# A change to a kernel

A Trainium2 kernel in raw Bass. Each change is traced through the code before it is run; then its result is given, and at the end why.

## The inputs

The reference program's inputs, by name, type and shape:

~~~text
x: float32 [2, 512, 128]
ctx_1024: float32 [2, 77, 128]
L0_attn_Wq: float32 [128, 128]
L0_attn_bq: float32 [128]
L0_attn_Wk: float32 [128, 128]
L0_attn_bk: float32 [128]
L0_attn_Wv: float32 [128, 128]
L0_attn_bv: float32 [128]
L0_xattn_Wq: float32 [128, 128]
L0_xattn_bq: float32 [128]
L0_xattn_Wk: float32 [128, 128]
L0_xattn_bk: float32 [128]
L0_xattn_Wv: float32 [128, 128]
L0_xattn_bv: float32 [128]
L0_ffn_Ws: float32 [128, 8]
L0_ffn_bs: float32 [8]
L0_ffn_W1: float32 [8, 128, 512]
L0_ffn_b1: float32 [8, 512]
L0_ffn_W2: float32 [8, 512, 128]
L0_ffn_b2: float32 [8, 128]
L1_attn_w_q: float32 [16, 64, 128]
L1_attn_w_k: float32 [16, 64, 128]
L1_attn_w_v: float32 [16, 64, 128]
L1_attn_w_o: float32 [128, 1024]
L1_xattn_Wq: float32 [128, 128]
L1_xattn_bq: float32 [128]
L1_xattn_Wk: float32 [128, 128]
L1_xattn_bk: float32 [128]
L1_xattn_Wv: float32 [128, 128]
L1_xattn_bv: float32 [128]
L1_xattn_Wo: float32 [128, 128]
L1_xattn_bo: float32 [128]
L1_ffn_Wr: float32 [8, 128]
L1_ffn_Wg: float32 [8, 512, 128]
L1_ffn_Wu: float32 [8, 512, 128]
L1_ffn_Wd: float32 [8, 128, 512]
~~~

## The kernel

This version passes the check below. Parts that the changes do not touch are left out, as marked.

~~~python
import concourse.bass as bass
from concourse import mybir
from contextlib import ExitStack
B, S, D, P = 2, 512, 128, 128
TB = S // P
NT = B * TB
NC = 77
E, F, FC = 8, 512, 4
H, DH = 16, 64
NP = H // 2
HX, DX = 16, 8
CAP = B * S // E
EPS = 1e-5
NEG = -1.0e30
GONE = -3.0e38
# ... lines 16 to 19 left out
        self.base, self.n = 0, 0
    def up(self):
        self.n += 1
        return 1
    def now(self):
        return self.base + self.n
    def loop(self, i, start, steps):
        self.base, self.n = start + i * steps, 0
    def at(self, value):
        self.base, self.n = value, 0
def decoder(nc, x_in, ctx_in, a0_wq, a0_bq, a0_wk, a0_bk, a0_wv, a0_bv, x0_wq, x0_bq, x0_wk, x0_bk, x0_wv,
# ... lines 31 to 33 left out
    ALU, ACT, X = mybir.AluOpType, mybir.ActivationFunctionType, mybir.AxisListType.X
    with ExitStack() as held:
        def sb(name, shape, dt=f32):
            return held.enter_context(nc.sbuf_tensor(name, shape, dt))
        def semaphore(name):
            return held.enter_context(nc.semaphore(name))
        ps = held.enter_context(nc.psum_tensor("ps", [P, 8, 512], f32))
        def tiles(bank, width=P):
            return ps[:, bank, 0:TB * width].rearrange("p (t n) -> p t n", n=width)
        def part(memory, at, *shape):
            size = 1
            for n in shape:
                size *= n
            names = " ".join("abcd"[:len(shape)])
            sizes = dict(zip("abcd", shape))
            return memory[:, at:at + size].rearrange(f"p ({names}) -> p {names}", **sizes)
# ... lines 50 to 65 left out
        fT_ps = semaphore("fT_ps")
        x_sum = semaphore("x_sum")
        stored = semaphore("stored")
        pool_step = semaphore("pool_step")
        constants = semaphore("constants")
        var_ready = semaphore("var_ready")
        rstd_ready = semaphore("rstd_ready")
        rinv_ready = semaphore("rinv_ready")
        pr_ready = semaphore("pr_ready")
# ... lines 75 to 103 left out
        kvc_ps = semaphore("kvc_ps")
        s_ps = semaphore("s_ps")
        ex_ready = semaphore("ex_ready")
# ... lines 107 to 114 left out
        dve_step = semaphore("dve_step")
        xn_ready = semaphore("xn_ready")
# ... lines 117 to 138 left out
        cat_ready = semaphore("cat_ready")
        top_step = semaphore("top_step")
# ... lines 141 to 147 stand in the diff
        ex0_ready = semaphore("ex0_ready")
        qx_ready = semaphore("qx_ready")
# ... lines 150 to 156 left out
        k2_ready = semaphore("k2_ready")
        ptc_ready = semaphore("ptc_ready")
# ... lines 159 to 165 stand in the diff
        probT_ps = semaphore("probT_ps")
        gather_ps = semaphore("gather_ps")
# ... lines 168 to 172 left out
        pt_ps = semaphore("pt_ps")
# ... lines 174 to 176 left out
        gu_ps = semaphore("gu_ps")
        half_ps = semaphore("half_ps")
# ... lines 179 to 184 stand in the diff
        ones = sb("ones", [P, P])
        ones16 = sb("ones16", [P, P], bf16)
        before16 = sb("before16", [P, P], bf16)
        later16 = sb("later16", [P, P], bf16)
        later_t16 = sb("later_t16", [P, P], bf16)
# ... lines 190 to 196 stand in the diff
        zeros16 = sb("zeros16", [P, 512], bf16)
        x = sb("x", [P, NT, D])
        xn = sb("xn", [P, NT, D])
        xnT = sb("xnT", [P, B * S])
# ... lines 201 to 205 left out
        NV = 6 + E * FC
# ... lines 207 to 212 left out
        def bias(name, k=0):
            return vec[:, VEC[name] + k:VEC[name] + k + 1]
        def bias_row(name, width=P, at=0):
            return row[0:1, ROW[name] + at:ROW[name] + at + width]
# ... lines 217 to 241 left out
        prob = sb("prob", [P, NT, E])
        rred = sb("rred", [P, 3, NT])
        probT = sb("probT", [P, B * S])
        hits = sb("hits", [P, B * S], bf16)
# ... lines 246 to 254 left out
        slot = sb("slot", [P, NT, E])
        sel_mem = sb("sel_mem", [P, 4 * B * S])
# ... lines 257 to 264 stand in the diff
        y = [sb(f"y{q}", [CAP, D]) for q in range(2)]
        wn = [sb(f"wn{q}", [P, 3, D]) for q in range(2)]
        wT = [sb(f"wT{q}", [P, 3, P]) for q in range(2)]
        q2 = [sb(f"q2_{q}", [P, S]) for q in range(2)]
        k2 = [sb(f"k2_{q}", [P, S]) for q in range(2)]
        v2 = [sb(f"v2_{q}", [P, TB, P]) for q in range(2)]
# ... lines 271 to 277 stand in the diff
        wo_sb = sb("wo_sb", [P, NP, P])
        woT = sb("woT", [P, NP, P])
        w_x1 = sb("w_x1", [P, 4, D])
        w_x1T = sb("w_x1T", [P, 4, D])
        kc = sb("kc", [P, B, NC])
        kh = sb("kh", [P, B, HX, NC])
        vh = sb("vh", [NC, B, HX, DX + 1])
        qc = sb("qc", [P, S])
# ... lines 286 to 288 left out
        dif = [part(ex_mem, q * TB * 2 * NC, TB, 2, NC) for q in range(2)]
        pk = [part(ex_mem, (2 + q) * TB * 2 * NC, TB, 2, NC) for q in range(2)]
        pkT = [part(sel_mem, half * 2 * S, 4, P)[0:NC] for half in range(2)]
        cx = part(sel_mem, 4 * S, B * HX // 2, TB, 2 * (DX + 1))
        cinv = sb("cinv", [P, HX // 2, TB, 2])
        cn = part(sel_mem, 4 * B * S - S, TB, D)
        cnT = hid_mem[:, 0:S]
# ... lines 296 to 302 stand in the diff
        gr = [sb(f"gr{s}", [P, S]) for s in range(2)]
        hg = [cat_mem[:, (14 + s) * S:(15 + s) * S] for s in range(2)]
        SCALE0 = float(D) ** -0.5
        SCALEX = float(DX) ** -0.5
# ... lines 307 to 311 left out
        def _(sp):
            for b in range(B):
                sp.dma_start(x[:, b * TB:(b + 1) * TB, :], x_in[b].rearrange("(t p) d -> p t d", p=P)).then_inc(in_tokens[b], 16)
                if b == 0:
# ... lines 316 to 324 left out
                    sp.dma_start(row[0:1, ROW["b2"]:ROW["b2"] + E * D], f0_b2.rearrange("(a e) d -> a (e d)", a=1)).then_inc(in_row, 16)
# ... lines 326 to 333 left out
            def load_f0(e, q):
                sp.dma_start(w1[q][:, :], f0_w1[e, :, :]).then_inc(in_f0[q], 16)
                sp.dma_start(w2[q][:, :, :], f0_w2[e, :, :].rearrange("(c p) d -> p c d", p=P)).then_inc(in_f0[q], 16)
# ... lines 337 to 363 left out
            for b in range(B):
                with sp.Fori(0, E // 2 - 1) as i:
                    for q in range(2):
                        sp.wait_ge(fT_ps, 3 * (E * b + 2 * i + q + 1))
                        load_f1(2 * i + q + 2, q)
                for q in range(2 if b + 1 < B else 0):
                    sp.wait_ge(fT_ps, 3 * (E * b + E - 1 + q))
# ... lines 371 to 377 left out
        def _(pool):
            own = Count()
            def keep_where(m, pattern, base, channel, fill, op=ALU.is_ge):
                pool.affine_select(out=m, in_=m, compare_op=op, fill=fill, base=base, pattern=pattern,
                                            channel_multiplier=channel).then_inc(pool_step, own.up())
                pool.wait_ge(pool_step, own.now())
            for m, value in ((minus_half, -0.5), (ident, 0.0), (ones, 1.0), (ones16, 1.0), (before16, 1.0),
# ... lines 385 to 391 stand in the diff
                              allow_small_or_imprecise_dtypes=True).then_inc(pool_step, own.up())
            pool.iota(row_id[:, :], pattern=[[0, 1]], base=0, channel_multiplier=1).then_inc(pool_step, own.up())
            pool.wait_ge(pool_step, own.now())
            keep_where(ident[:, :], [[-1, P]], 0, 1, 1.0, ALU.not_equal)
            pool.tensor_copy(ident16[:, :], ident[:, :]).then_inc(pool_step, own.up())
            pool.wait_ge(pool_step, own.now())
            keep_where(before16[:, :], [[1, P]], -1, -1, 0.0)
            keep_where(later16[:, :], [[1, P]], 0, -1, NEG)
            keep_where(later_t16[:, :], [[-1, P]], 0, 1, NEG)
            by_e = same_e16[:, :].rearrange("p (e j) -> p e j", e=E)
# ... lines 402 to 410 stand in the diff
                pool.wait_ge(var_ready, n + 1)
                pool.tensor_tensor(rstd[:, t], var_eps[:, t], minus_half[:, t], ALU.pow)\
# ... lines 413 to 422 stand in the diff
                pool.wait_ge(top8_ready, n + 1)
                if not isinstance(n, int) or n >= 2:
                    pool.wait_ge(exc_ready, n - 1)
                pool.tensor_tensor(dif[q][:, :, :, :], sc[q][:, :, :, :],
                                   top[q][:, :, :, 0:1].to_broadcast([P, TB, 2, NC]), ALU.subtract)\
# ... lines 428 to 438 left out
            def pair(g, k, q):
                divide(TB * g, 0)
                if not isinstance(k, int) or k >= 1:
                    gone(k - 1, 1 - q)
                divide(TB * g + 1, 1)
                if not isinstance(k, int) or k >= 1:
# ... lines 445 to 448 left out
            with pool.Fori(0, NP) as g:
                for c in range(TB):
                    divide(TB * g + c, c)
            for c in range(TB):
# ... lines 453 to 458 stand in the diff
                    pair(NP + 2 + 2 * i + k, 1 + 2 * i + k, 1 - k)
            pair(B * NP - 2, NP - 3, 1)
            pair(B * NP - 1, NP - 2, 0)
            for n in (NP - 2, NP - 1):
                gone(n, n % 2)
                pick(n, n % 2)
                shift(n + 1, 1 - n % 2)
# ... lines 466 to 471 stand in the diff
                    gone(n, q)
                    pick(n, q)
# ... lines 474 to 481 left out
        def _(dve):
# ... lines 483 to 494 left out
            def norm_apply(n):
                b = NORMS[n][1]
                dve.wait_ge(rstd_ready, n + 1)
                for t in range(b * TB, (b + 1) * TB):
                    dve.tensor_scalar(xn[:, t, :], x[:, t, :], mean_var[:, t, 0:1], rstd[:, t:t + 1],
                                      ALU.subtract, ALU.mult).then_inc(xn_ready, 1)
# ... lines 501 to 505 left out
            dve.wait_ge(constants, 1)
# ... lines 507 to 516 left out
            dve.tensor_reduce(wmax[0:3, 6:7], ps[0:3, 1, 0:P], X, ALU.max).then_inc(wmax_ready, 1)
            dve.wait_ge(wmax_ps, 1)
            dve.tensor_scalar(wstep[:, 0:3], ps[:, 1, P:P + 3], 2.0 / 256.0, None, ALU.mult).then_inc(dve_step, own.up())
            dve.wait_ge(dve_step, own.now())
            dve.reciprocal(wmax[:, 0:3], wstep[:, 0:3]).then_inc(dve_step, own.up())
            dve.wait_ge(dve_step, own.now())
            for k in range(3):
                dve.tensor_scalar(w_x0q[:, k, :], w_x0[:, k, :], wmax[:, k:k + 1], ROUND,
                                          ALU.mult, ALU.add).then_inc(dve_step, own.up())
            dve.wait_ge(dve_step, own.now())
            for k in range(3):
                dve.tensor_scalar(w_x0q[:, k, :], w_x0q[:, k, :], -ROUND, wstep[:, k:k + 1],
                                  ALU.add, ALU.mult).then_inc(w_x0q_ready, 1)
# ... lines 530 to 533 left out
            dve.tensor_scalar(kx[:, :, :], ps[:, 3, 0:B * NC].rearrange("p (b n) -> p b n", b=B),
                                      bias("x0_bk"), None, ALU.add).then_inc(dve_step, own.up())
            dve.tensor_copy(vx[:, :, :], ps[0:NC, 0, 0:B * D].rearrange("p (b n) -> p b n", b=B))\
               .then_inc(kvx_ready, 1)
            def a0_scores_max(b):
                for i in range(TB):
                    dve.wait_ge(s0_ps, TB * b + i + 1)
                    dve.tensor_reduce(mx4[:, b, i:i + 1], ps[:, i, 0:S - P * i], X, ALU.max).then_inc(dve_step, own.up())
                dve.wait_ge(dve_step, own.now())
                dve.tensor_reduce(mx4[:, b, 4:5], mx4[:, b, 0:TB], X, ALU.max).then_inc(mx_ready, 1)
                dve.wait_ge(mxT_ps, b + 1)
                dve.tensor_reduce(one_row[0:1, b:b + 1], ps[0:1, 4, 0:P], X, ALU.max).then_inc(dve_step, own.up())
# ... lines 546 to 550 left out
            def a0_finish(b):
                dve.wait_ge(sum_ps, b + 1)
                dve.tensor_reduce(sums[:, b, 4:5], ps[:, 4, 2 * P:2 * P + TB], X, ALU.add).then_inc(dve_step, own.up())
                dve.wait_ge(dve_step, own.now())
                dve.reciprocal(inv_sum[:, b:b + 1], sums[:, b, 4:5]).then_inc(dve_step, own.up())
# ... lines 556 to 558 left out
                dve.scalar_tensor_tensor(x[:, t, :], tiles(5 + b), inv_sum[:, b:b + 1], x[:, t, :],
                                                  ALU.mult, ALU.add).then_inc(dve_step, own.up())
# ... lines 561 to 571 left out
            for b in range(B):
                dve.wait_ge(sx_ps, b + 1)
                dve.tensor_reduce(xred[:, 0, :], tiles(2 + b, NC), X, ALU.max).then_inc(dve_step, own.up())
# ... lines 575 to 578 left out
                dve.tensor_reduce(xred[:, 1, :], px[:, :, :], X, ALU.add).then_inc(dve_step, own.up())
                dve.wait_ge(dve_step, own.now())
                dve.reciprocal(xred[:, 2, :], xred[:, 1, :]).then_inc(dve_step, own.up())
                dve.wait_ge(dve_step, own.now())
                dve.wait_ge(ox_ps, b + 1)
                for j in range(TB):
                    t = b * TB + j
                    dve.scalar_tensor_tensor(x[:, t, :], tiles(2 + b)[:, j, :], xred[:, 2, j:j + 1],
                                                     x[:, t, :], ALU.mult, ALU.add).then_inc(dve_step, own.up())
# ... lines 588 to 593 left out
            dve.tensor_reduce(rred[:, 0, :], lgv, X, ALU.max).then_inc(dve_step, own.up())
            dve.wait_ge(dve_step, own.now())
            dve.tensor_tensor(lg[:, :, :], lgv, wide(rred[:, 0, :]), ALU.subtract).then_inc(lg_ready, 1)
            dve.wait_ge(elg_ready, 1)
            dve.tensor_reduce(rred[:, 1, :], lg[:, :, :], X, ALU.add).then_inc(dve_step, own.up())
            dve.wait_ge(dve_step, own.now())
            dve.reciprocal(rred[:, 2, :], rred[:, 1, :]).then_inc(dve_step, own.up())
            dve.wait_ge(dve_step, own.now())
            dve.tensor_tensor(prob[:, :, :], lg[:, :, :], wide(rred[:, 2, :]), ALU.mult).then_inc(dve_step, own.up())
# ... lines 603 to 610 left out
            for k, shift in enumerate(SHIFTS):
                dve.tensor_scalar(hits[:, :], probT[:, :], trial[:, 0:1].bitcast(f32), None,
                                           ALU.is_ge, ALU.add, accum_out=count[:, k:k + 1]).then_inc(dve_step, own.up())
# ... lines 614 to 618 left out
                dve.tensor_scalar(digit[:, 0:1], ps[:, 7, 64:65], each, -float(2 ** shift),
                                           ALU.mult, ALU.add).then_inc(dve_step, own.up())
# ... lines 621 to 632 left out
            dve.tensor_tensor(picks[:, 0, 0:NT, :], prob[:, :, :], lv, ALU.is_gt).then_inc(picks_ready, 1)
            dve.tensor_tensor(picks[:, 1, 0:NT, :], prob[:, :, :], lv, ALU.is_equal).then_inc(picks_ready, 1)
# ... lines 635 to 639 left out
            dve.tensor_tensor(slot_eq[:, :, :], ranks[:, 1, 0:NT, :], total, ALU.add).then_inc(dve_step, own.up())
            dve.wait_ge(dve_step, own.now())
            dve.scalar_tensor_tensor(slot_eq[:, :, :], slot_eq[:, :, :], -FAR, picks[:, 1, 0:NT, :],
                                             ALU.add, ALU.mult).then_inc(dve_step, own.up())
            dve.scalar_tensor_tensor(slot[:, :, :], ranks[:, 0, 0:NT, :], -FAR, picks[:, 0, 0:NT, :],
                                              ALU.add, ALU.mult).then_inc(dve_step, own.up())
            dve.wait_ge(dve_step, own.now())
            dve.scalar_tensor_tensor(slot[:, :, :], slot[:, :, :], FAR, slot_eq[:, :, :],
                                              ALU.add, ALU.add).then_inc(dve_step, own.up())
# ... lines 649 to 676 left out
            for b in range(B):
                t = slice(b * TB, (b + 1) * TB)
                dve.tensor_tensor(x[:, t, :], x[:, t, :], tiles(6 + b), ALU.add).then_inc(dve_step, own.up())
# ... lines 680 to 682 left out
            dve.wait_ge(kvc_ps, 1)
            dve.tensor_scalar(kc[:, :, :], ps[:, 1, 0:B * NC].rearrange("p (b n) -> p b n", b=B),
                                       bias("x1_bk"), None, ALU.add).then_inc(dve_step, own.up())
            dve.wait_ge(dve_step, own.now())
# ... lines 687 to 692 stand in the diff
                   .then_inc(kvh_ready, 1)
            def row_max(u, c):
                s, n = c % 2, (c + 1) * P
                dve.wait_ge(s_ps, u + 1)
                dve.tensor_reduce(nmax[:, s, :], ps[:, 2 * s:2 * s + 2, 0:n], X, ALU.max, negate=True)\
                   .then_inc(nmax_ready, 1)
            def row_inv(u, c):
                s = c % 2
                dve.wait_ge(ex_ready, 2 * u + 2)
                dve.reciprocal(rinv[:, s, :], rsum[:, s, :]).then_inc(rinv_ready, 1)
            def evac_q(g, q):
                dve.wait_ge(q_ps, g + 1)
                dve.tensor_scalar(q2[q][:, :], ps[:, 7, :], float(DH) ** -0.5, None, ALU.mult)\
                   .then_inc(q_ready, 1)
            def evac_v(g, q):
# ... lines 708 to 713 left out
            def eight(n, q, r):
                if r == 0:
                    dve.wait_ge(half_ready, 2 * n + 2)
                    if not isinstance(n, int) or n >= 2:
# ... lines 718 to 724 left out
            def remove(q, r):
                src = sc[q] if r == 0 else wk[q]
                for k, (t, h) in enumerate(GROUPS):
# ... lines 728 to 730 left out
                    dve.match_replace(wk[q][:, t, h, :], top[q][:, t, h, 8 * r:8 * r + 8],
                                      src[:, t, h, :], GONE).then_inc(top_step, 1)
# ... lines 733 to 767 left out
            def add_attention(b):
                dve.wait_ge(wo_ps, b + 1)
                t = slice(b * TB, (b + 1) * TB)
                dve.tensor_tensor(x[:, t, :], x[:, t, :], tiles(7), ALU.add).then_inc(wo_used, 1)
# ... lines 772 to 778 left out
            def context_norm(b):
                dve.wait_ge(cx_ready, (b + 1) * NP + 1)
                part = cx[:, b * NP:(b + 1) * NP, :, :].rearrange("p n t (h d) -> p n t h d", h=2)
                for t in range(TB):
                    dve.reciprocal(cinv[:, :, t, :], part[:, :, t, :, DX]).then_inc(dve_step, own.up())
                dve.wait_ge(dve_step, own.now())
                for t in range(TB):
                    dve.tensor_tensor(cn[:, t, :].rearrange("p (n h d) -> p n h d", h=2, d=DX),
                                      part[:, :, t, :, 0:DX],
                                      cinv[:, :, t, :].unsqueeze(3).to_broadcast([P, NP, 2, DX]),
# ... lines 789 to 794 stand in the diff
                norm_stats(10 + b)
            def gates(b, bank):
                bt = slice(b * TB, (b + 1) * TB)
                lgb, pb, cb = lg[:, bt, :], prob[:, bt, :], comb[:, bt, :]
                wide_b = lambda a: a.unsqueeze(2).to_broadcast([P, TB, E])
                lgv = ps[:, bank, 0:TB * E].rearrange("p (t e) -> p t e", e=E)
                dve.wait_ge(lg_ps, 2 + b)
                dve.tensor_reduce(rred[:, 0, bt], lgv, X, ALU.max).then_inc(dve_step, own.up())
                dve.wait_ge(dve_step, own.now())
                dve.tensor_tensor(lgb, lgv, wide_b(rred[:, 0, bt]), ALU.subtract).then_inc(lg_ready, 1)
                dve.wait_ge(elg_ready, 2 + b)
                dve.tensor_reduce(rred[:, 1, bt], lgb, X, ALU.add).then_inc(dve_step, own.up())
                dve.wait_ge(dve_step, own.now())
                dve.reciprocal(rred[:, 2, bt], rred[:, 1, bt]).then_inc(dve_step, own.up())
                dve.wait_ge(dve_step, own.now())
# ... lines 810 to 840 stand in the diff
                dve.wait_ge(dve_step, own.now())
            def gate(j, s):
                dve.wait_ge(gr_ready, j + 1)
                dve.tensor_tensor(hg[s][:, :], gr[s][:, :], ps[:, 2 * s + 1, :], ALU.mult)\
                   .then_inc(hg_ready, 1)
            def combine(m, q, b):
                dve.wait_ge(d_ps, m + 1)
                if not isinstance(m, int) or m >= 1:
                    dve.wait_ge(x_sum, TB * m)
                for t in range(TB):
# ... lines 851 to 872 stand in the diff
            for c in range(2):
                row_max(c, c)
            row_inv(0, 0)
            pair(0, 0)
            with dve.Fori(0, NP // 2 - 1) as i:
# ... lines 878 to 880 left out
            pair(NP, 0, middle=bridge)
            pair(NP + 1, 1, k=0)
            with dve.Fori(0, 2) as i:
# ... lines 884 to 891 left out
            top32(NP - 1, (3,))
            evac_cx(NP - 2, 6)
# ... lines 894 to 906 stand in the diff
                    expert1(2 * i + q, q, 0, n=NP + 1 + 2 * i + q)
            expert1(E - 2, 0, 0, n=2 * NP - 1)
            expert1(E - 1, 1, 0)
            evac_cx(2 * NP - 1, 4)
            context_norm(1)
# ... lines 912 to 925 stand in the diff
            def norm_T(n):
                b = NORMS[n][1]
                act.wait_ge(xnT_ps, n + 1)
                act.activation(xnT[:, b * S:(b + 1) * S], ps[:, NORM_BANK[n], :], ACT.Copy)\
                   .then_inc(xnT_ready, 1)
            for b in range(B):
# ... lines 932 to 934 left out
                act.activation(qT[:, b * S:(b + 1) * S], ps[:, 5, :], ACT.Identity, bias=bias("a0_bq"))\
# ... lines 936 to 998 left out
            def evac_w(g, q):
                act.wait_ge(wT_ps, g + 1)
                act.activation(wT[q][:, :, :], ps[:, 7, 0:3 * P].rearrange("p (k n) -> p k n", k=3), ACT.Copy)\
                   .then_inc(wT_ready, 1)
            def evac_k(g, q):
                act.wait_ge(k_ps, g + 1)
                act.activation(k2[q][:, :], ps[:, 7, :], ACT.Copy)\
                   .then_inc(k2_ready, 1)
# ... lines 1007 to 1017 stand in the diff
                act.wait_ge(pt_ps, u + 1)
                act.activation(prT[s][:, :, 0:n], ps[:, 4:6, 0:n], ACT.Copy)\
                   .then_inc(ptc_ready, 1)
            def scores(n, q, half, bank):
                act.wait_ge(half_ps, 2 * n + half + 1)
                if not isinstance(n, int) or n >= 2:
                    act.wait_ge(gone_ready, n - 1)
                    act.wait_ge(dif_ready, n - 1)
                act.activation(sc[q][:, 2 * half:2 * half + 2, :, :].rearrange("p t h n -> p (t h n)"),
                               ps[:, bank, 0:4 * NC], ACT.Copy).then_inc(half_ready, 1)
# ... lines 1028 to 1033 left out
            def weights_T(n, half, bank):
                act.wait_ge(pkT_ps, 2 * n + half + 1)
                if not isinstance(n, int) or n >= 1:
                    act.wait_ge(cx_ps, n)
                act.activation(pkT[half][:, :, :], tiles(bank)[0:NC], ACT.Copy).then_inc(pkT_ready, 1)
            def pair(g, q, weights=True, last=False, k=None, middle=None):
                some = k is not None and not (isinstance(k, int) and k == 0)
                for c in range(TB):
                    u = TB * g + c
                    if not last and c == 1:
# ... lines 1044 to 1053 stand in the diff
                    if k is not None and c < 2:
                        scores(k + 1, q, c, 7)
                    if k is not None and c == 3:
# ... lines 1057 to 1063 left out
            with act.Fori(0, NP // 2 - 1) as i:
# ... lines 1065 to 1070 left out
            act.activation(qc[:, :], ps[:, 7, :], ACT.Identity, bias=bias("x1_bq")).then_inc(qc_ready, 1)
# ... lines 1072 to 1084 left out
            act.activation(qc[:, :], ps[:, 7, :], ACT.Identity, bias=bias("x1_bq")).then_inc(qc_ready, 1)
# ... lines 1086 to 1091 left out
            def evac_cn(b):
                act.wait_ge(cnT_ps, b + 1)
                act.activation(cnT[:, :], ps[:, 4, :], ACT.Copy).then_inc(cnT_ready, 1)
            def gates(b):
                act.wait_ge(lg_ready, 2 + b)
                act.activation(lg[:, b * TB:(b + 1) * TB, :], lg[:, b * TB:(b + 1) * TB, :], ACT.Exp)\
                   .then_inc(elg_ready, 1)
            def relu(j, s):
                act.wait_ge(gu_ps, j + 1)
# ... lines 1101 to 1111 stand in the diff
                            scores(n + 1, q, jj, 4)
                        if jj >= 2:
# ... lines 1114 to 1141 stand in the diff
            expert1(2 * E - 1, 1, last=True)
        @block.tensor
        def _(pe):
            def mm(dst, lhsT, rhs, start=True, stop=True, shared=False):
                return pe.matmul(dst, lhsT, rhs, start=start, stop=stop, skip_group_check=shared)
            def later(e, n):
                return not isinstance(e, int) or e >= n
            def norm_T(n):
                b = NORMS[n][1]
                pe.wait_ge(xn_ready, TB * (n + 1))
# ... lines 1152 to 1158 left out
            def tile(a, t):
                return a[:, t * P:(t + 1) * P]
            pe.wait_ge(constants, 1)
            pe.wait_ge(in_vec, 16 * 7)
            pe.transpose(ps[:, 0, 0:NV], vec_rows[:, :], ident[0:NV, 0:NV]).then_inc(vec_ps, 1)
# ... lines 1164 to 1168 left out
            pe.transpose(ps[0:3, 1, 0:P], wmax[:, 0:3], ident[:, :]).then_inc(wmaxT_ps, 1)
            pe.wait_ge(wmax_ready, 4)
            mm(ps[:, 1, P:P + 3], wmax[0:3, 6:7].to_broadcast([3, P]), ident[0:3, 0:3]).then_inc(wmax_ps, 1)
# ... lines 1172 to 1197 left out
            for b in range(B):
# ... lines 1199 to 1207 left out
                pe.transpose(ps[0:1, 4, 0:P], mx4[:, b, 4:5], ident[:, :]).then_inc(mxT_ps, 1)
                pe.wait_ge(mx1_ready, b + 1)
                mm(ps[:, 4, P:P + 1], ones[0:1, :], one_row[0:1, 2 + b:3 + b]).then_inc(nmax_ps, 1)
                pe.wait_ge(ex0_ready, TB * (b + 1))
                mm(ps[:, 4, 2 * P:2 * P + TB], ones[:, :], sums[:, b, 0:TB]).then_inc(sum_ps, 1)
# ... lines 1213 to 1254 left out
            pe.transpose(ps[:, 7, 0:P], trial[:, 0:1].bitcast(f32).to_broadcast([P, P]), ident[:, :]).then_inc(least_ps, 1)
# ... lines 1256 to 1271 left out
            def expert0(e, q):
# ... lines 1273 to 1292 left out
                if later(e, 1):
                    pe.wait_ge(h_ready, FC * e)
# ... lines 1295 to 1297 left out
                pe.wait_ge(h_ready, FC * (e + 1))
                for c in range(FC):
                    mm(ps[:, 5, 0:D], hid[q][:, c, :], w2[q][:, c, :], start=c == 0, stop=False)
                mm(ps[:, 5, 0:D], ones[0:1, :], row[0:1, bass.ds(ROW["b2"] + D * e, D)], start=False).then_inc(y_ps, 1)
# ... lines 1302 to 1313 left out
            for p in range(NP):
                last = pe.transpose(tiles(2 + p // TB)[:, p % TB, :], wo_sb[:, p, :], ident[:, :])
            last.then_inc(woT_ps, 1)
            pe.wait_ge(in_wr, 16)
            pe.transpose(ps[:, 5, 0:E], wr[:, :], ident[0:E, 0:E]).then_inc(wrT_ps, 1)
            pe.wait_ge(x1T_ready, 1)
            mm(ps[:, 1, 0:B * NC], w_x1T[:, 1, :], ctxT[:, :, :])
            pe.wait_ge(woT_ready, 2)
            for b in range(B):
# ... lines 1323 to 1329 stand in the diff
                if later(g, 1):
                    pe.wait_ge(v2_ready, g)
                pe.wait_ge(in_a1[q], 24 * (g - q) + 48)
                for k in range(3):
                    last = pe.transpose(tiles(7)[:, k, :], wn[q][:, k, :], ident[:, :])
                last.then_inc(wT_ps, 1)
# ... lines 1336 to 1346 left out
            def scores(g, q, c):
# ... lines 1348 to 1353 left out
                for h in range(2):
                    r = slice(DH * h, DH * (h + 1))
# ... lines 1356 to 1359 left out
            def turn(u, c):
                s = c % 2
                pe.wait_ge(pr_ready, u + 1)
                if later(u, 1):
# ... lines 1364 to 1370 stand in the diff
                pe.wait_ge(ptc_ready, u + 1)
                if c == 0:
                    pe.wait_ge(v2_ready, g + 1)
                    if later(g, 1):
# ... lines 1375 to 1389 left out
            def queries(b):
                pe.wait_ge(xnT_ready, 9 + b)
                mm(ps[:, 7, :], w_x1T[:, 0, :], tokens(b)).then_inc(qc_ps, 1)
# ... lines 1393 to 1397 left out
            def weights_x(n, q, half, bank):
                pe.wait_ge(pk_ready, n + 1)
                for t in (2 * half, 2 * half + 1):
                    for h in range(2):
                        last = pe.transpose(tiles(bank)[0:NC, 2 * (t % 2) + h, :], pk[q][:, t, h, :], ident[:, :])
                last.then_inc(pkT_ps, 1)
            def context(n, p, b, bank):
                pe.wait_ge(pkT_ready, 2 * n + 2)
                for t in range(TB):
                    for h in range(2):
                        at = (2 * t + h) * (DX + 1)
                        last = mm(ps[:, bank, at:at + DX + 1], pkT[t // 2][:, 2 * (t % 2) + h, :],
                                  vh[:, b, bass.ds(2 * p + h, 1), :])
                last.then_inc(cx_ps, 1)
# ... lines 1412 to 1419 stand in the diff
                for t in range(TB):
                    last = pe.transpose(tiles(4)[:, t, :], cn[:, t, :], ident[:, :])
                last.then_inc(cnT_ps, 1)
            def route(b, bank):
                pe.wait_ge(xnT_ready, 11 + b)
                for t in range(TB):
                    last = mm(ps[:, bank, t * E:(t + 1) * E], tile(tokens(b), t), wrT[:, :])
                last.then_inc(lg_ps, 1)
            def pair(g, q, b_next, weights=True, last=False, k=None, middle=None):
                some = k is not None and later(k, 1)
# ... lines 1430 to 1494 left out
            pe.wait_ge(kvh_ready, HX + B)
# ... lines 1496 to 1534 left out
            pe.wait_ge(cx_ready, NP)
            context(NP - 1, NP - 1, 0, 6)
# ... lines 1537 to 1556 stand in the diff
                mm(ps[:, 2 * s + 1, :], fT[q][:, 1, c, :], tokens(b)).then_inc(gu_ps, 1)
# ... lines 1558 to 1564 stand in the diff
                    last = mm(tiles(5 + q)[:, t, :], tile(hg[c % 2], t), fT[q][:, 2, c, :],
                              start=c == 0 and t == 0, stop=c == FC - 1, shared=True)
                if c == FC - 1:
                    last.then_inc(d_ps, 1)
            def expert1(m, q, b, n=None, ahead=True, end=False, last=False):
                for c in range(FC):
                    if c + 1 < FC:
                        up(m, q, b, c + 1)
                    elif not end:
                        up(m + 1, 1 - q, b, 0)
                    if not last and c < 3:
                        turn_f(m + 1, 1 - q, c)
                    if n is not None:
                        if c == 0:
                            pe.wait_ge(cx_ready, n)
                        if c == 1 and ahead:
                            pe.wait_ge(half_ready, 2 * n + 3)
                        if c == 2 and ahead:
                            pe.wait_ge(half_ready, 2 * n + 4)
                        if c == 3:
                            pe.wait_ge(pkT_ready, 2 * n - 1)
                        if c < 2 and ahead:
                            scores_x(n + 1 - NP, 1, c, 4)
                        if c >= 2:
                            weights_x(n - 1, q, c - 2, 4)
                    down(m, q, c)
                if n is not None:
                    context(n - 1, n - 1 - NP, 1, 4)
# ... lines 1593 to 1661 left out
~~~

## The check

Each version is built for the chip and then run in the instruction-level simulator with its race detector on. The run must end, and the outputs must be finite and agree with the reference within bounds. A version can fail by a data race, a semaphore race, a deadlock, NaN or inf, wrong values, a read of memory that it has not written, or a refusal by the build. The simulator fills memory that was never written with NaN and refuses most reads of bytes that still belong to an earlier tile.

## Change 1, to the kernel above

~~~diff
--- before.py
+++ after.py
@@ -141,7 +141,6 @@
         top_begun = semaphore("top_begun")
         cn_ready = semaphore("cn_ready")
         hg_ready = semaphore("hg_ready")
-        fTd_ready = semaphore("fTd_ready")
         xnT_ready = semaphore("xnT_ready")
         q0_ready = semaphore("q0_ready")
         v0_ready = semaphore("v0_ready")
@@ -159,7 +158,7 @@
         pkT_ready = semaphore("pkT_ready")
         qc_ready = semaphore("qc_ready")
         cnT_ready = semaphore("cnT_ready")
-        fTa_ready = semaphore("fTa_ready")
+        fT_ready = semaphore("fT_ready")
         xnT_ps = semaphore("xnT_ps")
         qx_ps = semaphore("qx_ps")
         pxT_ps = semaphore("pxT_ps")
@@ -179,6 +178,8 @@
         half_ready = semaphore("half_ready")
         gone_mask_ready = semaphore("gone_mask_ready")
         wo_used = semaphore("wo_used")
+        bo_ready = semaphore("bo_ready")
+        bias_added = semaphore("bias_added")
         xo_used = semaphore("xo_used")
         ident = sb("ident", [P, P])
         ident16 = sb("ident16", [P, P], bf16)
@@ -190,7 +191,6 @@
         same_e16 = sb("same_e16", [P, P], bf16)
         slots = sb("slots", [P, P])
         head_mask = sb("head_mask", [P, HX])
-        lower8 = sb("lower8", [P, E, E])
         minus_half = sb("minus_half", [P, NT])
         row_id = sb("row_id", [P, 1], i32)
         digits = sb("digits", [P, 8], i32)
@@ -257,8 +257,9 @@
         sel = [part(sel_mem, q * B * S, NT, CAP) for q in range(2)]
         selT = [part(sel_mem, (2 + q) * B * S, NT, P) for q in range(2)]
         prob16 = sel[1]
-        w1 = [sb(f"w1_{q}", [P, F]) for q in range(2)]
-        w2 = [sb(f"w2_{q}", [P, FC, D]) for q in range(2)]
+        w12_mem = sb("w12_mem", [P, 4 * F])
+        w1 = [w12_mem[:, q * F:(q + 1) * F] for q in range(2)]
+        w2 = [part(w12_mem, (2 + q) * F, FC, D) for q in range(2)]
         xin = [sb(f"xin{q}", [P, CAP + 1]) for q in range(2)]
         hid_mem = sb("hid_mem", [P, 2 * FC * CAP])
         hid = [part(hid_mem, q * FC * CAP, FC, CAP) for q in range(2)]
@@ -271,7 +272,7 @@
         nmax = sb("nmax", [P, 2, 2])
         rsum = sb("rsum", [P, 2, 2])
         rinv = sb("rinv", [P, 2, 2])
-        pr = [sb(f"pr{s}", [P, 2, S]) for s in range(2)]
+        pr = [sb(f"pr{s}", [P, 2, S]) for s in range(2)] + [part(w12_mem, 2 * s * S, 2, S) for s in range(2)]
         prT = [sb(f"prT{s}", [P, 2, S]) for s in range(2)]
         cat_mem = sb("cat_mem", [P, B * NP * S])
         catT = part(cat_mem, 0, B * NP, S)
@@ -296,7 +297,8 @@
         wr = sb("wr", [E, D])
         wrT = sb("wrT", [P, E])
         rank = sb("rank", [P, NT, E])
-        pair_cmp = part(cat_mem, 12 * FC * P, 2, NT, E, E)
+        bo_rows = sb("bo_rows", [P, D])
+        two = sb("two", [P, NT, E])
         comb = sb("comb", [P, NT, E])
         fn = [part(cat_mem, 3 * q * FC * P, 3, FC, P) for q in range(2)]
         fT = [part(cat_mem, 3 * (2 + q) * FC * P, 3, FC, P) for q in range(2)]
@@ -385,7 +387,6 @@
                              (later16, 0.0), (later_t16, 0.0), (same_e16, 1.0), (head_mask, 1.0),
                              (zeros16, 0.0)):
                 pool.memset(m[:, :], value).then_inc(pool_step, own.up())
-            pool.memset(lower8[:, :, :], 1.0).then_inc(pool_step, own.up())
             pool.memset(picks[:, :, NT, :], 0.0).then_inc(pool_step, own.up())
             pool.memset(vh[:, :, :, :], 1.0).then_inc(pool_step, own.up())
             pool.iota(slots[:, :], pattern=[[1, P]], base=0, channel_multiplier=0,
@@ -402,9 +403,8 @@
             keep_where(by_e, [[-16, E], [0, 16]], 0, 1, 0.0)
             keep_where(by_e, [[16, E], [0, 16]], 15, -1, 0.0)
             keep_where(head_mask[:, :], [[-DX, HX]], 0, 1, 0.0)
-            keep_where(head_mask[:, :], [[DX, HX]], DX - 1, -1, 0.0)
-            pool.affine_select(out=lower8[:, :, :], in_=lower8[:, :, :], compare_op=ALU.is_ge, fill=0.0, base=-1,
-                               pattern=[[1, E], [-1, E]], channel_multiplier=0).then_inc(constants, 1)
+            pool.affine_select(out=head_mask[:, :], in_=head_mask[:, :], compare_op=ALU.is_ge, fill=0.0,
+                               base=DX - 1, pattern=[[DX, HX]], channel_multiplier=-1).then_inc(constants, 1)
             def rstd_of(n):
                 b = NORMS[n][1]
                 t = slice(b * TB, (b + 1) * TB)
@@ -413,10 +413,16 @@
                     .then_inc(rstd_ready, 1)
             for n in range(8):
                 rstd_of(n)
+            def add_bo(b):
+                t = slice(b * TB, (b + 1) * TB)
+                pool.wait_ge(bo_ready, 1)
+                pool.wait_ge(xn_ready, TB * (9 + b))
+                pool.tensor_tensor(x[:, t, :], x[:, t, :], bo_rows[:, :].unsqueeze(1).to_broadcast([P, TB, D]),
+                                   ALU.add).then_inc(bias_added, 1)
             def divide(u, c):
                 s, n = c % 2, (c + 1) * P
                 pool.wait_ge(rinv_ready, u + 1)
-                pool.tensor_tensor(pr[s][:, :, 0:n], pr[s][:, :, 0:n],
+                pool.tensor_tensor(pr[c][:, :, 0:n], pr[c][:, :, 0:n],
                                    rinv[:, s, :].unsqueeze(2).to_broadcast([P, 2, n]), ALU.mult)\
                     .then_inc(pr_ready, 1)
             def shift(n, q):
@@ -453,6 +459,8 @@
                 divide(TB * NP + c, c)
                 if c == 1:
                     rstd_of(8)
+                if c == 3:
+                    add_bo(0)
             pair(NP + 1, 0, 0)
             with pool.Fori(0, 2) as i:
                 for k in range(2):
@@ -466,6 +474,7 @@
                 if n == NP - 2:
                     rstd_of(9)
             rstd_of(10)
+            add_bo(1)
             with pool.Fori(0, NP // 2 - 1) as i:
                 for q in range(2):
                     n = NP + 2 * i + q
@@ -687,6 +696,7 @@
             for h in range(HX):
                 dve.tensor_scalar(kh[:, :, h, :], kc[:, :, :], head_mask[:, h:h + 1], None, ALU.mult)\
                    .then_inc(kvh_ready, 1)
+            dve.tensor_copy(bo_rows[:, :], ps[:, 2, B * D:B * D + D]).then_inc(bo_ready, 1)
             for b in range(B):
                 dve.tensor_copy(vh[:, b, :, 0:DX],
                                 ps[0:NC, 2, b * D:(b + 1) * D].rearrange("p (h d) -> p h d", h=HX))\
@@ -789,6 +799,7 @@
                                       ALU.mult).then_inc(cn_ready, 1)
             def add_context(b, bank):
                 dve.wait_ge(xo_ps, b + 1)
+                dve.wait_ge(bias_added, b + 1)
                 t = slice(b * TB, (b + 1) * TB)
                 dve.tensor_tensor(x[:, t, :], x[:, t, :], tiles(bank), ALU.add).then_inc(xo_used, 1)
                 dve.wait_ge(xo_used, b + 1)
@@ -810,31 +821,20 @@
                 dve.tensor_tensor(pb, lgb, wide_b(rred[:, 2, bt]), ALU.mult).then_inc(dve_step, own.up())
                 dve.wait_ge(dve_step, own.now())
                 for t in range(b * TB, (b + 1) * TB):
-                    mine = prob[:, t, :].unsqueeze(2).to_broadcast([P, E, E])
-                    others = prob[:, t, :].unsqueeze(1).to_broadcast([P, E, E])
-                    dve.tensor_tensor(pair_cmp[:, 0, t, :, :], others, mine, ALU.is_gt)\
+                    dve.max(two[:, t, :], prob[:, t, :]).then_inc(dve_step, own.up())
+                dve.wait_ge(dve_step, own.now())
+                dve.tensor_tensor(rred[:, 0, bt], two[:, bt, 0], two[:, bt, 1], ALU.add)\
+                   .then_inc(dve_step, own.up())
+                dve.memset(two[:, bt, 2:E], GONE).then_inc(dve_step, own.up())
+                dve.wait_ge(dve_step, own.now())
+                for t in range(b * TB, (b + 1) * TB):
+                    dve.match_replace(rank[:, t, :], two[:, t, :], prob[:, t, :], -1.0)\
                        .then_inc(dve_step, own.up())
-                    dve.tensor_tensor(pair_cmp[:, 1, t, :, :], others, mine, ALU.is_equal)\
-                       .then_inc(dve_step, own.up())
-                dve.wait_ge(dve_step, own.now())
-                for t in range(b * TB, (b + 1) * TB):
-                    dve.tensor_tensor(pair_cmp[:, 1, t, :, :], pair_cmp[:, 1, t, :, :], lower8[:, :, :],
-                                      ALU.mult).then_inc(dve_step, own.up())
-                dve.wait_ge(dve_step, own.now())
-                dve.tensor_tensor(pair_cmp[:, 0, bt, :, :], pair_cmp[:, 0, bt, :, :],
-                                  pair_cmp[:, 1, bt, :, :], ALU.add).then_inc(dve_step, own.up())
-                dve.wait_ge(dve_step, own.now())
-                dve.tensor_reduce(rank[:, bt, :], pair_cmp[:, 0, bt, :, :], X, ALU.add)\
-                   .then_inc(dve_step, own.up())
-                dve.wait_ge(dve_step, own.now())
-                dve.scalar_tensor_tensor(cb, rank[:, bt, :], 1.5, pb, ALU.is_lt, ALU.mult)\
-                   .then_inc(dve_step, own.up())
-                dve.wait_ge(dve_step, own.now())
-                dve.tensor_reduce(rred[:, 0, bt], cb, X, ALU.add).then_inc(dve_step, own.up())
-                dve.wait_ge(dve_step, own.now())
                 dve.tensor_scalar(rred[:, 1, bt], rred[:, 0, bt], float(2.0 ** -23), None, ALU.add)\
                    .then_inc(dve_step, own.up())
                 dve.wait_ge(dve_step, own.now())
+                dve.scalar_tensor_tensor(cb, rank[:, bt, :], 0.0, pb, ALU.is_lt, ALU.mult)\
+                   .then_inc(dve_step, own.up())
                 dve.reciprocal(rred[:, 2, bt], rred[:, 1, bt]).then_inc(dve_step, own.up())
                 dve.wait_ge(dve_step, own.now())
                 dve.tensor_tensor(cb, cb, wide_b(rred[:, 2, bt]), ALU.mult).then_inc(dve_step, own.up())
@@ -851,22 +851,19 @@
                     k = b * TB + t
                     dve.scalar_tensor_tensor(x[:, k, :], tiles(5 + q)[:, t, :], comb[:, k, bass.ds(m - E * b, 1)],
                                              x[:, k, :], ALU.mult, ALU.add).then_inc(x_sum, 1)
-            def evac_f(m, q):
-                dve.wait_ge(fT_ps, 3 * m + 2)
-                dve.tensor_copy(fT[q][:, 1, :, :], tiles(7)).then_inc(fTd_ready, 1)
-            def expert1(m, q, b, n=None, x_too=True, first=False, last=False):
+            def expert1(m, q, b, n=None, first=False, middle=None):
                 for jj in range(FC):
                     gate(FC * m + jj, jj % 2)
                     if jj == 0 and not first:
                         combine(m - 1, 1 - q, b)
                     if n is not None:
                         eight(n, 1 - q, jj)
-                    if jj == 1 and not last:
-                        evac_f(m + 1, 1 - q)
                     if n is not None:
                         remove(1 - q, jj)
                         if jj == FC - 1:
                             evac_cx(n - 1, 4)
+                    if jj == 1 and middle is not None:
+                        middle()
             dve.sem_inc(cx_ready, 1)
             evac_q(0, 0)
             evac_v(0, 0)
@@ -894,13 +891,11 @@
             top32(NP, (0, 1))
             evac_cx(NP - 1, 6)
             context_norm(0)
-            evac_f(0, 0)
             top32(NP, (2,))
             add_context(0, 5)
             top32(NP, (3,))
             norm_apply(10)
-            gates(0, 6)
-            expert1(0, 0, 0, n=NP + 1, first=True)
+            expert1(0, 0, 0, n=NP + 1, first=True, middle=lambda: gates(0, 6))
             expert1(1, 1, 0, n=NP + 2)
             with dve.Fori(1, E // 2 - 1) as i:
                 for q in range(2):
@@ -912,14 +907,13 @@
             combine(E - 1, 1, 0)
             add_context(1, 4)
             norm_apply(11)
-            gates(1, 4)
-            expert1(E, 0, 1, first=True)
+            expert1(E, 0, 1, first=True, middle=lambda: gates(1, 4))
             expert1(E + 1, 1, 1)
             with dve.Fori(E // 2 + 1, E - 1) as i:
                 for q in range(2):
                     expert1(2 * i + q, q, 1)
             expert1(2 * E - 2, 0, 1)
-            expert1(2 * E - 1, 1, 1, last=True)
+            expert1(2 * E - 1, 1, 1)
             combine(2 * E - 1, 1, 1)
         @block.scalar
         def _(act):
@@ -1007,11 +1001,12 @@
             def exps(u, c):
                 s, n = c % 2, (c + 1) * P
                 act.wait_ge(nmax_ready, u + 1)
+                if not isinstance(u, int) or u >= TB:
+                    act.wait_ge(pt_ps, u - TB + 1)
                 if not isinstance(u, int) or u >= 2:
-                    act.wait_ge(pt_ps, u - 1)
                     act.wait_ge(rinv_ready, u - 1)
                 for h in range(2):
-                    act.activation(pr[s][:, h, 0:n], ps[:, 2 * s + h, 0:n], ACT.Exp, bias=nmax[:, s, h:h + 1], accum_out=rsum[:, s, h:h + 1])\
+                    act.activation(pr[c][:, h, 0:n], ps[:, 2 * s + h, 0:n], ACT.Exp, bias=nmax[:, s, h:h + 1], accum_out=rsum[:, s, h:h + 1])\
                        .then_inc(ex_ready, 1)
             def evac_pt(u, c):
                 s, n = c % 2, (c + 1) * P
@@ -1044,10 +1039,10 @@
                         evac_k(g + 1, 1 - q)
                     if some and c == 3:
                         weights_T(k - 1, 0, 7)
+                    if some and c == 3:
+                        weights_T(k - 1, 1, 7)
                     if not (last and c >= 2):
                         exps(u + 2, (c + 2) % TB)
-                    if some and c == 3:
-                        weights_T(k - 1, 1, 7)
                     evac_pt(u, c)
                     if weights and c == 2:
                         evac_w(g + 2, q)
@@ -1101,11 +1096,11 @@
                 act.activation(gr[s][:, :], ps[:, 2 * s, :], ACT.Relu).then_inc(gr_ready, 1)
             def evac_f(m, q, k):
                 act.wait_ge(fT_ps, 3 * m + k + 1)
-                act.activation(fT[q][:, k, :, :], tiles(7), ACT.Copy).then_inc(fTa_ready, 1)
-            def expert1(m, q, n=None, ahead=True, last=False):
+                act.activation(fT[q][:, k, :, :], tiles(7), ACT.Copy).then_inc(fT_ready, 1)
+            def expert1(m, q, n=None, ahead=True, last=False, middle=None):
                 for jj in range(FC):
                     relu(FC * m + jj, jj % 2)
-                    if not last and jj in (0, 2):
+                    if not last and jj < 3:
                         evac_f(m + 1, 1 - q, jj)
                     if n is not None:
                         if jj < 2 and ahead:
@@ -1114,28 +1109,30 @@
                             weights_T(n - 1, jj - 2, 4)
                         if jj == 3:
                             weights_x(n, 1 - q)
-            for k in (0, 2):
+                    if jj == 1 and middle is not None:
+                        middle()
+            for k in range(3):
                 evac_f(0, 0, k)
             weights_x(NP, 0)
             evac_cn(0)
             norm_T(10)
-            gates(0)
-            for q in range(2):
-                expert1(q, q, n=NP + 1 + q)
+            expert1(0, 0, n=NP + 1, middle=lambda: gates(0))
+            expert1(1, 1, n=NP + 2)
             with act.Fori(1, E // 2 - 1) as i:
                 for q in range(2):
                     expert1(2 * i + q, q, n=NP + 1 + 2 * i + q)
             expert1(E - 2, 0, n=2 * NP - 1, ahead=False)
             for jj in range(FC):
                 relu(FC * (E - 1) + jj, jj % 2)
-                if jj in (0, 2):
+                if jj < 3:
                     evac_f(E, 0, jj)
                 if jj in (1, 2):
                     weights_T(2 * NP - 1, jj - 1, 4)
             evac_cn(1)
             norm_T(11)
-            gates(1)
-            with act.Fori(E // 2, E - 1) as i:
+            expert1(E, 0, middle=lambda: gates(1))
+            expert1(E + 1, 1)
+            with act.Fori(E // 2 + 1, E - 1) as i:
                 for q in range(2):
                     expert1(2 * i + q, q)
             expert1(2 * E - 2, 0)
@@ -1323,7 +1320,7 @@
                 vo = ps[0:NC, 2, b * D:(b + 1) * D]
                 mm(vo, ctxT[:, b, :], w_x1T[:, 2, :], stop=False)
                 last = mm(vo, ones[0:1, 0:NC], bias_row("x1_bv"), start=False)
-            last.then_inc(kvc_ps, 1)
+            mm(ps[:, 2, B * D:B * D + D], ones[0:1, :], bias_row("x1_bo")).then_inc(kvc_ps, 1)
             for b in range(B):
                 norm_T(6 + b)
             def weights_T(g, q):
@@ -1364,7 +1361,7 @@
                     pe.wait_ge(ptc_ready, u)
                 for h in range(2):
                     for k in range(c + 1):
-                        last = pe.transpose(tiles(4 + h)[:, k, :], pr[s][:, h, k * P:(k + 1) * P], ident[:, :])
+                        last = pe.transpose(tiles(4 + h)[:, k, :], pr[c][:, h, k * P:(k + 1) * P], ident[:, :])
                 last.then_inc(pt_ps, 1)
             def values(g, q, c):
                 u, s = TB * g + c, c % 2
@@ -1412,8 +1409,7 @@
             def project_context(b, bank):
                 pe.wait_ge(cnT_ready, b + 1)
                 for t in range(TB):
-                    mm(tiles(bank)[:, t, :], tile(cnT, t), w_x1T[:, 3, :], stop=False)
-                    last = mm(tiles(bank)[:, t, :], ones[0:1, :], bias_row("x1_bo"), start=False)
+                    last = mm(tiles(bank)[:, t, :], tile(cnT, t), w_x1T[:, 3, :])
                 last.then_inc(xo_ps, 1)
             def context_T(b):
                 pe.wait_ge(cn_ready, TB * (b + 1))
@@ -1537,20 +1533,15 @@
             def turn_f(m, q, k):
                 if k == 0:
                     pe.wait_ge(in_f1[q], 24 * (m - q) + 48)
-                    if later(m, 1):
-                        pe.wait_ge(fTa_ready, 2 * m)
-                elif k == 1:
-                    pe.wait_ge(fTa_ready, 2 * m + 1)
-                else:
-                    pe.wait_ge(fTd_ready, m + 1)
+                if k > 0 or later(m, 1):
+                    pe.wait_ge(fT_ready, 3 * m + k)
                 for c in range(FC):
                     last = pe.transpose(tiles(7)[:, c, :], fn[q][:, k, c, :], ident[:, :])
                 last.then_inc(fT_ps, 1)
             def up(m, q, b, c):
                 s, j = c % 2, FC * m + c
                 if c == 0:
-                    pe.wait_ge(fTa_ready, 2 * m + 1)
-                    pe.wait_ge(fTd_ready, m + 1)
+                    pe.wait_ge(fT_ready, 3 * m + 2)
                 if later(j, 2):
                     pe.wait_ge(hg_ready, j - 1)
                 mm(ps[:, 2 * s, :], fT[q][:, 0, c, :], tokens(b))
@@ -1558,7 +1549,7 @@
             def down(m, q, c):
                 pe.wait_ge(hg_ready, FC * m + c + 1)
                 if c == 0:
-                    pe.wait_ge(fTa_ready, 2 * m + 2)
+                    pe.wait_ge(fT_ready, 3 * m + 3)
                     if later(m, 2):
                         pe.wait_ge(x_sum, TB * (m - 1))
                 for t in range(TB):
~~~

### Trace

1. Hunks in order.
- Semaphores: `fTa_ready` and `fTd_ready` become `fT_ready`; `bo_ready` and `bias_added` are new.
- SBUF: `lower8` goes; `w1`/`w2` become views of `w12_mem` [P,2048]; `pr[2]`, `pr[3]` are views of the same bytes; `pair_cmp` goes; `bo_rows` and `two` are new.
- Pool: the last `head_mask` select raises `constants`; `add_bo` is new; `divide` uses `pr[c]`.
- DVE: a `bo_rows` copy from bank 2, a `bias_added` wait, a new top-2 in `gates`, `evac_f` removed, `gates` moved into `expert1` as `middle`.
- ACT: `exps` waits and buffer, order of `weights_T`, all three `evac_f`, `gates` as `middle`.
- PE: a bias matmul into bank 2, `turn` reads `pr[c]`, no bias in `project_context`, new `fT_ready` counts.

2. Space. `lower8` was 256 B per partition; `bo_rows` is 512 B and `two` 256 B. `w12_mem` is 8192 B, what the four old tensors took. Net growth is 512 B, and semaphores net +1. Small.

3. Views of `w12_mem`. `w1`: 0–511, 512–1023. `w2`: 1024–1535, 1536–2047, each FC*D = 512. `pr[2]`: 0–1023, `pr[3]`: 1024–2047. In bounds. Is `exps(2,2)` early enough to overwrite weights still read by `expert0`? It waits `nmax_ready` 3, from `row_max(2,2)`, which waits `s_ps` 3, from a PE matmul after all expert0 matmuls. The Trainium skill says matmuls complete in program order. Weight loads were awaited by those matmuls. Closed.

4. `head_mask`. `base=DX - 1, pattern=[[DX, HX]], channel_multiplier=-1, fill=0.0` equals the removed `keep_where`. `constants` still rises on Pool's last constant, earlier ones having been waited through `pool_step`. Closed.

5. Bias rows. `mm(ps[:, 2, B * D:B * D + D], ones[0:1, :], bias_row("x1_bo"))` writes columns 256–383 of bank 2. Its start flag clears bits of the bank, not data (Trainium skill, PSUM), and the `vo` groups are finished. `kvc_ps` now rises there, later than before, so `kc` and `vh` readers stay covered. DVE copies `bo_rows` and `vh` from the same bank behind the same `kvc_ps` wait, so the DVE wait that protects those protects this. The DMA that loads the `x1_bo` part of `row` and its wait are in lines left out.

6. `add_bo(0)`. It waits `xn_ready` 36, i.e. `norm_apply(8)` has read x of b=0. It writes tokens of b=0; the next printed reader is `add_context(0,5)`, which waits `bias_added` 1. Deadlock? Pool has passed `rstd_of(8)` at c == 1, so `norm_apply(8)` can go. `add_bo(1)` waits `xn_ready` 40 and follows `rstd_of(10)`; `norm_apply(9)` does not need either. `combine` for b=0 touches other x tiles. Both operands are SBUF, legal for Pool. Closed.

7. Top-2 in `gates`. `dve.max(two[:, t, :], prob[:, t, :])` gives 8 sorted values of 8; wait. The sum reads elements 0 and 1 while the memset writes 2:E, disjoint; wait. `match_replace` puts -1 where the top two stand, GONE matching nothing; `cb = (rank < 0) * pb`. `rred[:, 1]` is written from a completed `rred[:, 0]`, and the wait after it also covers the `match_replace` outputs. The reciprocal and `cb` are waited before the product. A tie at second place takes one occurrence, as the old rank with `lower8` did. Values agree.

8. `gates` as `middle`. DVE after jj 1 of expert 0 waits `lg_ps` 2; ACT after its jj 1 waits `lg_ready` 2. DVE reaches its middle with `gr_ready` 2, raised by `relu(1)` before ACT's middle. `eight` for n = NP+1 needs scores issued earlier by ACT. No cycle. Does down(1) overwrite bank 6 before DVE reads logits? It waits `hg_ready` 5, from `gate(4)`, after the middle. `comb` is first read by `combine(0)` in expert 1. For b=1 bank 4 has no printed expert use without n. Closed.

9. `fT_ready`. Expert m gives 3m+1, 3m+2, 3m+3. `turn_f` k waits 3m+k, so bank 7 is free; m=0, k=0 skips it as before. `up` needs 3m+2 (parts 0, 1), `down` 3m+3. Middle trip m=3: ACT jj=1 wants `fT_ps` 14, PE at c=1 gives it after `fT_ready` 13 from jj=0. For E-1, jj=1: `evac_f(E,0,1)` comes before `weights_T`, so `turn_f(E,0,2)` can run. ACT covers E, E+1, then E+2..2E-3, then the last two. Counts agree.

10. `exps`. `pr[c]` is reused after TB: u=4 waits `pt_ps` 1, the turn of u=0. `rsum[s]` is kept by `rinv_ready` u-1. What else did the old `pt_ps` u-1 protect? `rinv[:, s, :]`: `row_inv(u)` overwrites what `divide(u-2)` reads. ACT now knows, through `evac_pt(u-3)` before `exps(u)`, only `divide(u-3)`. So is `row_inv(u)` unordered with `divide(u-2)`?

11. Other chains. DVE begins `row_max(0)`, `row_max(1)`, `row_inv(0)`, which suggests `row_inv(u)` follows `row_max(u+1)`. That waits `s_ps` u+2, from scores(u+1) on PE. If PE issues scores(u+1) after turn(u-2), `pr_ready` u-1 orders `divide(u-2)`. With PE in either order scores(u), turn(u-2) or turn first, scores(u+1) comes an iteration later, so it holds. At the tail there is no `row_max(u+1)`; there `eight(n, q, 0)` waits `half_ready` 2n+2, from ACT scores at c=1, issued at or after that trip's `evac_pt` by the printed order. The remaining `top32(NP - 1, (3,))` suggests rounds 0–2 come before it. The bodies of DVE and PE `pair` are left out, so this is likely rather than shown.

12. ACT order at c == 3. `weights_T(k - 1, 1, 7)` now precedes `exps(u + 2)`. PE's second half would have to depend on `exps(u+2)` for a cycle; `turn(u)` needs only `exps(u)`, and `values(u)` needs `evac_pt(u)`, which followed this copy already. The PE position is left out; no printed line makes a cycle.

13. Weighing. Counts, values, banks and space close. The riskiest access is `row_inv`'s write of `rinv` against `divide` two steps back; the `s_ps` wait in the following `row_max` most likely closes it. Should it fail, it would be a data race. The forecast is a pass, with that reservation.

Verdict before the run: it passes the check (chance of passing: 66 in 100).

### Result

The version failed with a data race.

~~~text
RaceCondition: Single-core race (core 0)
WRITE(rinv) without proper synchronization with prior op READ(rinv) which is Pool instruction #117, but this WRITE is only synchronized with Pool instructions through #115.
Prior Instruction I-484 :  PL TensorTensor wait:S[rinv_ready]>=62 out=[dt.float32@pr1_set:[[1024, 128], [512, 2], [1, 256]]] in=[dt.float32@pr1_set:[[1024, 128], [512, 2], [1, 256]], dt.float32@rinv_set+2:[[4, 128], [1, 2], [0, 256]]] op=AluOpType.mult  update:S[pr_ready]++1
Current Instruction I-2161 : DVE Reciprocal wait:S[ex_ready]>=128 out=[dt.float32@rinv_set+2:[[4, 128], [1, 2]]] in=[dt.float32@rsum_set+2:[[4, 128], [1, 2]]]  update:S[rinv_ready]++1
~~~

## Trying a fix

Step 10 found it: `row_inv(63)` (`ex_ready` 128) overwrites `rinv[:, 1, :]` unordered with `divide(61)` (`rinv_ready` 62), since `exps` lost `pt_ps` `u - 1`. Step 11's tail argument fails. DVE needs `pr_ready` at `u - 1`; waiting in `row_inv` keeps the four-buffer `exps`.

~~~diff
--- before.py
+++ after.py
@@ -710,4 +710,6 @@
                 s = c % 2
                 dve.wait_ge(ex_ready, 2 * u + 2)
+                if not isinstance(u, int) or u >= 2:
+                    dve.wait_ge(pr_ready, u - 1)
                 dve.reciprocal(rinv[:, s, :], rsum[:, s, :]).then_inc(rinv_ready, 1)
             def evac_q(g, q):
~~~

`divide(u - 2)` raises `pr_ready` to `u - 1`, so every overwrite of a `rinv` half follows its last read. The old `exps` wait forced the same order through `turn`, so a new cycle is unlikely; later increments come from Pool in order, after the counted ones. The remaining risk is a fault hidden behind this one: the new `gates`, `add_bo(1)` and the merged `fT_ready` counts had probably not all run. Their printed counts and accesses agree. Chance of passing: 85 in 100.

The patched version passed the check.

The run confirms that the added `pr_ready` wait clears the race and that no fault hid behind it in the simulator; the patched version was not run on a chip. This cures the fault: the wait reaches exactly the last reader of the slot. `row_inv(u)` writes the half of `rinv` that `divide(u - 2)` reads, so running the two side by side was the race itself. The four `pr` buffers and the looser `exps` wait stay. The forecast's guess about what had run remains unproven.

## Why change 1 failed

The rule is the message's: a write must be synchronized with the earlier read. Before the change the chain `divide(u-2)`, `pr_ready` u-1, `turn(u-2)`, `pt_ps` u-1, `exps(u)`, `ex_ready`, `row_inv(u)` gave that order.

A chip can be harmed (not run): the Trainium skill's architecture overview calls unsynchronized access by independent engines a real hazard, and `divide(61)` could scale by the wrong reciprocals.

The trace in hindsight. Step 10 posed the right question with the right count. Step 11 closed it wrongly. It noted that "At the tail there is no `row_max(u+1)`", then let "`eight(n, q, 0)` waits `half_ready` 2n+2" stand in, assuming that this call runs before `row_inv(63)`. No printed line says so.

With u = 63, `exps(63)` waits `pt_ps` 60 and stands before `evac_pt(61)` in ACT's `pair`, so the printed chain reaches `divide(60)` and stops. Nothing printed took the removed wait's place at the last trip.

Step 13 then called a protection that the tail lacks "most likely" and forecast a pass. The message reports the last u; that fits step 11's view of earlier trips, though it does not prove it. The counts in steps 2 and 9 hold, and the patched version's pass fits them.

To carry over. When a wait is loosened because one buffer got more slots, list every other buffer that the old wait ordered (here `rinv`, still two slots) and test the last trip, where a later iteration's wait no longer helps.
